# A change to a kernel

A Trainium2 kernel in raw Bass. Each change is traced through the code before it is run; then its result is given, and at the end why.

## The inputs

The reference program's inputs, by name, type and shape:

~~~text
L0_attn_x: float32 [4, 512, 128]
L0_attn_W: float32 [32, 128]
L0_attn_b: float32 [32]
L0_ffn_U1: float32 [128, 32]
L0_ffn_V1: float32 [32, 512]
L0_ffn_b1: float32 [512]
L0_ffn_U2: float32 [512, 32]
L0_ffn_V2: float32 [32, 128]
L0_ffn_b2: float32 [128]
L0_c: float32 [4, 128]
L0_wmod: float32 [128, 768]
L1_attn_Wa: float32 [128, 128]
L1_attn_ba: float32 [128]
L1_attn_Wb: float32 [128, 128]
L1_attn_bb: float32 [128]
L1_attn_Wc: float32 [128, 128]
L1_attn_bc: float32 [128]
L1_ffn_r1_w: float32 [64, 134]
L1_ffn_r1_b: float32 [64]
L1_ffn_r2_w: float32 [32, 64]
L1_ffn_w_up: float32 [32, 512, 128]
L1_ffn_w_down: float32 [32, 128, 256]
L1_ffn_a_up: float32 [16, 256, 128]
L1_ffn_a_down: float32 [16, 128, 128]
L1_c: float32 [4, 128]
L1_wmod: float32 [128, 768]
L2_attn_Wq: float32 [128, 1024]
L2_attn_Wk: float32 [128, 1024]
L2_attn_Wv: float32 [128, 1024]
L2_attn_Wo: float32 [1024, 128]
L2_attn_bo: float32 [128]
L2_ffn_W_r: float32 [128, 128]
L2_ffn_W_k: float32 [128, 128]
L2_ffn_W_v: float32 [128, 128]
L2_ffn_mu_r: float32 [128]
L2_ffn_mu_k: float32 [128]
L2_c: float32 [4, 128]
L2_wmod: float32 [128, 768]
L3_attn_wq: float32 [1024, 128]
L3_attn_wk: float32 [256, 128]
L3_attn_wv: float32 [256, 128]
L3_attn_wo: float32 [128, 1024]
L3_attn_q_norm_w: float32 [64]
L3_attn_k_norm_w: float32 [64]
L3_ffn_wqkv: float32 [2, 128, 1536]
L3_ffn_q_scale: float32 [2, 64]
L3_ffn_k_scale: float32 [2, 64]
L3_ffn_wo: float32 [2, 512, 128]
L3_ffn_ln_g: float32 [2, 128]
L3_ffn_ln_b: float32 [2, 128]
L3_ffn_w1: float32 [2, 128, 682]
L3_ffn_b1: float32 [2, 682]
L3_ffn_w2: float32 [2, 341, 128]
L3_ffn_b2: float32 [2, 128]
L3_c: float32 [4, 128]
L3_wmod: float32 [128, 768]
~~~

## The kernel

This version passes the check below. Parts that the changes do not touch are left out, as marked.

~~~python
from contextlib import ExitStack
import numpy as np
import concourse.bass as bass
from concourse import mybir
F32 = mybir.dt.float32
U32 = mybir.dt.uint32
ALU = mybir.AluOpType
ACT = mybir.ActivationFunctionType
AX_X = mybir.AxisListType.X
C = 128
B = 4
T = 512
# ... lines 13 to 22 left out
E = 32
CAP = int(1.25 * N / E)
# ... lines 25 to 32 left out
HID = int(C * 4 * 2 / 3)
VEC = {}
for _name, _n in (("ffn0_b1", 4), ("ffn0_b2", 1), ("scan_ba", 1), ("scan_bb", 1), ("scan_bc", 1),
# ... lines 36 to 39 left out
    VEC[_name] = (sum(n for _, n in VEC.values()), _n)
NVEC = sum(n for _, n in VEC.values())
def adaln_blocks(nc, d, out):
    ctx = ExitStack()
    with ctx:
# ... lines 45 to 54 left out
        def sem(name):
            if name not in sems:
                sems[name] = ctx.enter_context(nc.semaphore(name))
            return sems[name]
        pair = ctx.enter_context(nc.psum_tensor("pair", [128, 2, 512], F32))
        bank = [pair[:, i, :] for i in range(2)]
# ... lines 61 to 90 left out
        att_mask = sb("att_mask", [128, T])
# ... lines 92 to 116 left out
        def hh(b, lo, n):
            return h[:, b, PAD + lo:PAD + lo + n]
# ... lines 119 to 139 left out
        def ln_centred(pe, k, b):
# ... lines 141 to 147 left out
            if n >= 3:
                pe.wait_ge(sem("ln_normed"), n if 24 <= n < 28 else n - 1 if n >= 30 else n - 2)
# ... lines 150 to 157 left out
        def ln_pe(pe, k, before=None, behind_two=None, behind=None):
            def centred(b):
                if before:
                    before(b)
# ... lines 162 to 177 left out
        def ln_root(act, k, b):
# ... lines 179 to 182 left out
            nc.scalar.activation(ln_log[:, n % 2, :], bank[1 if n >= 28 else 3][:, :], ACT.Ln,
                                 bias=eps_col[:, 0:1]).then_inc(sem("ln_log"), 1)
            act.wait_ge(sem("ln_log"), n + 1)
            if n >= 2:
                act.wait_ge(sem("ln_normed"), n - 1)
            nc.scalar.activation(ln_rstd[:, n % 2, :], ln_log[:, n % 2, :], ACT.Exp, scale=-0.5) \
# ... lines 189 to 198 left out
        def ln_normed(dve, k, b):
# ... lines 200 to 203 left out
            nc.vector.tensor_tensor(ln_norm[:, n % 2, :], ln_bank(n), ln_rstd[:, n % 2, :],
                                    ALU.mult).then_inc(sem("ln_normed"), 1)
        def ln_dve(dve, k, ahead=None):
            for b in range(B):
                if ahead:
                    ahead(b)
                ln_normed(dve, k, b)
        def ln_scaled(pool, k, b):
# ... lines 212 to 214 left out
            pool.wait_ge(sem("ln_normed"), n + 1)
            dst = conv_h[:, T * b:T * b + T] if k == 0 else mlp_in[b] if k >= 8 else hb(b)
            scale, bias = (scale1(k, b), shift(k, b)) if k < 8 else (v("ln_g", k - 8), v("ln_b", k - 8))
            nc.gpsimd.tensor_scalar(dst, ln_norm[:, n % 2, :], scale, bias, ALU.mult, ALU.add) \
# ... lines 219 to 232 left out
        def mod_dve(dve, bank_at, lo, hi):
            raw = bank_at[:, 24 * lo:24 * hi].rearrange("p (l i j b) -> p l i j b", i=2, j=3, b=B)
            into = mod[:, lo:hi, :, :].rearrange("p l (i j) b -> p l i j b", j=3)
            above, below = gate_above[:, lo:hi, :, :], gate_below[:, lo:hi, :, :]
            for l in range(hi - lo):
# ... lines 238 to 240 left out
            for l in range(hi - lo):
# ... lines 242 to 245 left out
            for l in range(hi - lo):
# ... lines 247 to 250 left out
            for l in range(hi - lo):
# ... lines 252 to 269 left out
        def conv_pe(pe):
# ... lines 271 to 277 left out
            pe.wait_ge(sem("ln_normed"), 4)
# ... lines 279 to 295 left out
        def htok_act(act, b, base, source):
            act.wait_ge(sem("htok_raw"), base + b + 1)
            nc.scalar.activation(htok[:, TB * b:TB * b + TB, :],
                                 source[:, :].rearrange("p (i c) -> p i c", i=TB), ACT.Copy) \
              .then_inc(sem("htok_ready"), 1)
        def conv_act(act):
            act.wait_ge(sem("conv_shifted"), 1)
            nc.scalar.activation(logit[:, :, :], logit[:, :, :], ACT.Exp).then_inc(sem("conv_exp"), 1)
# ... lines 304 to 306 left out
            for b in range(B):
                act.wait_ge(sem("conv_band"), 2 * b + 2)
                nc.scalar.activation(bank[4 + b][:, :], zeros[:, :], ACT.Copy).then_inc(sem("pv_zeroed"), 1)
# ... lines 310 to 347 left out
        def lr_pe(pe):
# ... lines 349 to 352 left out
            def up(b):
# ... lines 354 to 356 left out
                for f in range(FB):
                    lo = 32 * f
                    pe.matmul(bank[4 + f][:, :], lr_v1[lo:lo + 32, :], lr_p[lo:lo + 32, b, :],
# ... lines 360 to 379 left out
            pe.wait_ge(sem("ln_normed"), 8)
# ... lines 381 to 387 left out
        def lr_act(act):
            for b in range(B):
                if b >= 2:
                    act.wait_ge(sem("lr_q_raw"), b - 1)
                for f in range(FB):
                    act.wait_ge(sem("up_raw"), FB * b + f + 1)
                    nc.scalar.activation(lr_h[:, b % 2, f, :], bank[4 + f][:, :], ACT.Gelu_apprx_tanh,
                                         bias=v("ffn0_b1", f)).then_inc(sem("up_acted"), 1)
# ... lines 396 to 429 left out
        def scan_pe(pe):
            pe.wait_ge(sem("ln_normed"), 12)
# ... lines 432 to 438 left out
        def scan_act(act):
            for b in range(B):
                if b >= 2:
                    act.wait_ge(sem("x_ready"), 8 + b - 1)
                for i, (dst, f, bias) in enumerate(((scan_a, ACT.Sigmoid, "scan_ba"), (scan_b, ACT.Tanh, "scan_bb"),
                                                    (scan_c, ACT.Sigmoid, "scan_bc"))):
                    act.wait_ge(sem("scan_raw"), 3 * b + i + 1)
                    nc.scalar.activation(dst[:, b % 2, :], scan_banks(b)[i][:, :], f, bias=v(bias)) \
# ... lines 447 to 483 left out
        score = tmp_sb("score", [128, 4, B, E])
# ... lines 485 to 507 left out
        row = tmp_sb("row", [CAP, E])
# ... lines 509 to 534 left out
        def moe_pe(pe):
            pe.wait_ge(sem("moe_loaded"), 112)
            pe.wait_ge(sem("ln_normed"), 16)
# ... lines 538 to 564 left out
            for g in range(4):
                last = pe.transpose(bank[5][:, 128 * g:128 * g + 128],
                                    score[:, g, :, :].rearrange("p j e -> p (j e)"), ident[:, :])
# ... lines 568 to 637 left out
        def moe_act_engine(act):
# ... lines 639 to 644 left out
            for b in range(B):
                act.wait_ge(sem("moe_hid_raw"), b + 1)
                nc.scalar.activation(r_hid[:, b, :], bank[b][0:64, :], ACT.Gelu, bias=v("r1_b")[0:64, :]) \
                  .then_inc(sem("moe_hid_ready"), 1)
            act.wait_ge(sem("moe_shifted"), 1)
            nc.scalar.activation(prob[:, :, :], prob[:, :, :], ACT.Exp).then_inc(sem("moe_acted_on"), 1)
            nc.scalar.preload_act_table(ACT.Silu)
            def turned(g):
                act.wait_ge(sem("xgT_raw"), g + 1)
                nc.scalar.activation(xgT[:, g % 4, :], bank[6 + g % 2][:, 256:256 + 2 * CAP], ACT.Copy) \
# ... lines 655 to 678 left out
        def moe_dve(dve):
# ... lines 680 to 716 left out
            nc.vector.tensor_tensor(score[:, :, :, :].rearrange("p g j e -> p j g e"),
# ... lines 718 to 785 left out
            L(nc.vector.tensor_copy(row[:, :], bank[0][0:CAP, 0:E]))
            L(nc.vector.tensor_tensor(row[:, :], row[:, :], bank[0][0:CAP, E:2 * E], ALU.add))
            nc.vector.tensor_copy(row_from[:, :], row[:, :]).then_inc(sem("moe_rows"), 1)
            L(nc.vector.tensor_scalar(row_none[:, :], row[:, :], 0.0, 4.0 * N, ALU.is_equal, ALU.mult))
            L(nc.vector.tensor_tensor(row[:, :], row[:, :], row_none[:, :], ALU.add))
            nc.vector.tensor_copy(row_to[:, :], row[:, :]).then_inc(sem("moe_rows"), 1)
# ... lines 792 to 838 left out
            sp.wait_ge(sem("htok_ready"), 2 * B)
            for k in range(2):
                sp.dma_start(rows_of(htok_dram, k, 0, TILES), htok[:, :, :]).then_inc(sem("moe_zeroed"), 16)
            sp.wait_ge(sem("moe_best"), 1)
            for j in range(B):
                sp.dma_start(cand[:, j, 0:CAP], best[E * j:E * j + E, :]).then_inc(sem("moe_spread"), 16)
            for u in range(2, 4):
                sp.dma_start(moe_w[u][:, :], d["moe_w"][u, :, :]).then_inc(sem(f"moe_w_loaded{u}"), 16)
            for g in range(4, G):
                sp.wait_ge(sem("moe_y"), g - 3)
                sp.dma_start(moe_w[g % 4][:, :], d["moe_w"][g, :, :]).then_inc(sem(f"moe_w_loaded{g % 4}"), 16)
            for i in range(4):
                sp.wait_ge(sem(f"moe_stored{i}"), 32 * (G // 4))
            for b in range(B):
                for k in range(2):
                    sp.dma_start(y_tok[:, k, TB * b:TB * b + TB, :], rows_of(y_dram, k, TB * b, TB)) \
                      .then_inc(sem(f"rows_loaded{b}"), 16)
        def moe_near_pool(pool):
            pool.wait_ge(sem("moe_loaded"), 112)
            nc.gpsimd.tensor_scalar(r1_z[:, :], r1_z[:, :], 1.0 / C, None, ALU.mult).then_inc(sem("moe_near"), 1)
            for b in range(B):
                pool.wait_ge(sem("moe_magnitude"), b + 1)
                nc.gpsimd.tensor_scalar(near_zero[:, b, :], near_zero[:, b, :], 1e-6, None, ALU.is_lt) \
                  .then_inc(sem("moe_near"), 1)
        def moe_pool(pool):
            def fetch(g):
                for q in range(2):
                    nc.gpsimd.indirect_dma_start(
                        xg[:, g % 8, q, :], None, htok_dram,
                        bass.IndirectOffsetOnAxis(row_from[:, 2 * g + q:2 * g + q + 1], 0)) \
                      .then_inc(sem(f"rows_fetched{g % 4}"), 16)
            pool.wait_ge(sem("moe_zeroed"), 16 * (2 * B + 3))
            pool.wait_ge(sem("moe_rows"), 1)
            for g in range(AHEAD):
                if g >= 4:
                    pool.wait_ge(sem(f"rows_fetched{g % 4}"), 32)
                fetch(g)
            pool.wait_ge(sem("moe_rows"), 2)
            for g in range(G):
                pool.wait_ge(sem("moe_y_read"), g + 1)
                for q in range(2):
                    nc.gpsimd.indirect_dma_start(
                        y_dram, bass.IndirectOffsetOnAxis(row_to[:, 2 * g + q:2 * g + q + 1], 0), y_slot[g % 4][:, q, :],
                        None, bounds_check=2 * N, oob_is_err=False).then_inc(sem(f"moe_stored{g % 4}"), 16)
                if g + AHEAD < G:
                    fetch(g + AHEAD)
# ... lines 885 to 893 stand in the diff
        CHUNK_AT = {c: 128 * (4 * f + i) for f, fill in enumerate(FILLS) for i, c in enumerate(fill)}
        q_rope = [tmp_sb(f"q_rope{i}", [128, T]) for i in range(2)]
        k_rope = [tmp_sb(f"k_rope{i}", [128, T]) for i in range(2)]
        rope_part = [tmp_sb(f"rope_part{i}", [128, T]) for i in range(4)]
        v_tok = [tmp_sb(f"v_tok{i}", [128, TB, 128]) for i in range(3)]
        soft = [tmp_sb(f"soft{i}", [128, 2, 1280]) for i in range(2)]
        softT = tmp_sb("softT", [128, len(FILLS) * 512])
        neg_max = tmp_sb("neg_max", [128, 2, 8])
        exp_sum = tmp_sb("exp_sum", [128, 2, 8])
        exp_inv = tmp_sb("exp_inv", [128, 2, 8])
        head_out = [tmp_sb(f"head_out{i}", [128, T]) for i in range(2)]
# ... lines 905 to 914 stand in the diff
            b, p = divmod(u, PAIRS)
            if piece == 0 and p == 0:
                pe.wait_ge(sem("h_ready"), 16 + b + 1)
            if u or piece:
                pe.wait_ge(sem("proj_read"), 3 * u + piece)
            if piece < 2:
                last = pe.matmul(bank[0][:, :], att_w[:, p, piece, :], hb(b), start=True, stop=True)
            else:
                for t in range(TB):
# ... lines 924 to 953 stand in the diff
            if chunks[0] == 0:
                if u:
                    pe.wait_ge(sem("pair_added"), added(u - 1))
                pe.wait_ge(sem("proj_read"), 3 * u + 3)
            for jc in chunks:
                pe.wait_ge(sem("pt_ready"), 5 * u + (2, 4, 5, 4)[jc])
                for hd in range(2):
                    lo, at = 64 * hd, CHUNK_AT[hd, jc, jc]
                    last = pe.matmul(bank[7][lo:lo + 64, 128 * jc:T], v_tok[u % 3][:, jc, lo:lo + 64],
                                     softT[:, at:at + T - 128 * jc], start=(jc == 0), stop=(jc == 2))
            if jc == 2:
                last.then_inc(sem("pv_raw"), 1)
        def att_output(pe, u):
            pe.wait_ge(sem("pv_read"), u + 1)
            pe.matmul(bank[7][:, :], att_wo[:, u % PAIRS, :], head_out[u % 2][:, :], start=True, stop=True) \
              .then_inc(sem("att_out"), 1)
        def norm4_pe(pe):
            moe_out_pe(pe, 0)
            moe_out_pe(pe, 1)
            ln_centred(pe, 4, 0)
            ln_variance(pe, 4, 0)
            moe_out_pe(pe, 2)
            ln_centred(pe, 4, 1)
            ln_variance(pe, 4, 1)
            moe_out_pe(pe, 3)
            pe.wait_ge(sem("att_w_loaded"), 32)
            att_project(pe, 0, 0)
            ln_centred(pe, 4, 2)
            ln_variance(pe, 4, 2)
            ln_centred(pe, 4, 3)
            att_project(pe, 0, 1)
# ... lines 985 to 1038 stand in the diff
                ln_squared(act, 4, b)
                ln_root(act, 4, b)
        def att_act(act):
            def transposed(u, f):
# ... lines 1043 to 1049 stand in the diff
                if u >= 3:
                    act.wait_ge(sem("pv_raw"), B + u - 2)
# ... lines 1052 to 1088 stand in the diff
            for b in range(3):
                ln_root(act, 5, b)
                if b < 2:
                    ln_squared(act, 5, b + 1)
        def att_rope(dve, u, piece):
            dve.wait_ge(sem("proj_raw"), 3 * u + piece + 1)
            if u:
                dve.wait_ge(sem("roped"), 4 * u - 2 + 2 * piece)
# ... lines 1097 to 1109 stand in the diff
                moe_sums_dve(dve, b)
                moe_add_dve(dve, b - 1)
            ln_normed(dve, 4, 0)
            moe_add_dve(dve, B - 1)
            ln_normed(dve, 4, 1)
            dve.wait_ge(sem("att_tables"), 32)
            att_rope(dve, 0, 0)
            ln_normed(dve, 4, 2)
            att_rope(dve, 0, 1)
            ln_normed(dve, 4, 3)
        def att_dve(dve):
            def inverse(u, half):
# ... lines 1122 to 1132 stand in the diff
            def heads(u):
                dve.wait_ge(sem("pv_raw"), B + u + 1)
                if u >= 2:
                    dve.wait_ge(sem("att_out"), u - 1)
                nc.vector.tensor_copy(head_out[u % 2][:, :], bank[7][:, :]).then_inc(sem("pv_read"), 1)
            def add(u):
                b = u // PAIRS
                if u % PAIRS == 0:
                    dve.wait_ge(sem("h_ready"), 16 + b + 1)
                    nc.vector.tensor_scalar(x[:, b, :], x[:, b, :], gate_bo[:, b:b + 1], None, ALU.add) \
                      .then_inc(sem("pair_added"), 1)
                dve.wait_ge(sem("att_out"), u + 1)
                dve.wait_ge(sem("pair_added"), added(u) - 1)
                nc.vector.scalar_tensor_tensor(x[:, b, :], bank[7][:, :], gate(4, b), x[:, b, :], ALU.mult, ALU.add) \
# ... lines 1147 to 1179 stand in the diff
        def att_pool(pool):
            def rope(u, piece):
                into = (q_rope, k_rope)[piece][u % 2]
                pool.wait_ge(sem("proj_read"), 3 * u + piece + 1)
# ... lines 1184 to 1190 stand in the diff
            ln_scaled(pool, 4, 0)
            ln_scaled(pool, 4, 1)
            pool.wait_ge(sem("att_tables"), 32)
            for u in range(UNITS):
                rope(u, 0)
                rope(u, 1)
                if u == 0:
                    ln_scaled(pool, 4, 2)
                    ln_scaled(pool, 4, 3)
        next_block()
        shifted = tmp_sb("shifted", [C, B, TP])
        scaled_tab = tmp_sb("scaled_tab", [128, 4, T])
        mask_bf = tmp_sb("mask_bf", [128, NBLK * 128], mybir.dt.bfloat16)
        ident_bf = tmp_sb("ident_bf", [128, 128], mybir.dt.bfloat16)
        under.append(scope[0])
        scope[0] = ExitStack()
        mix_move, mix_r = scaled_tab[:, 0:2, :], scaled_tab[:, 2:4, :]
        mix_k, mix_gate = shifted[:, 0:2, PAD:TP], shifted[:, 2:4, PAD:TP]
        mix_below = [zeros[:, :], att_mask[:, :]]
        mix_square = htok[:, 8:16, :].rearrange("p (i t) c -> p i (t c)", i=2)
        def mix_products(pe, b):
            pe.wait_ge(sem("mix_in"), 2 * b + 2)
            if b:
                pe.wait_ge(sem("x_ready"), 16 + b)
            pe.matmul(bank[5][:, :], mix_w[:, 0, :], mix_r[:, b % 2, :], start=True, stop=True) \
              .then_inc(sem("mix_kr"), 1)
            pe.matmul(bank[4][:, :], mix_w[:, 1, :], mix_k[:, b % 2, :], start=True, stop=True) \
              .then_inc(sem("mix_kr"), 1)
        def mix_values(pe, b):
            pe.wait_ge(sem("mix_squared"), b + 1)
            pe.matmul(bank[4][:, :], mix_w[:, 2, :], mix_square[:, b % 2, :], start=True, stop=True) \
              .then_inc(sem("mix_v"), 1)
        def mix_gates(act, b):
            e, below = mix_gate[:, b % 2, :], mix_below[b % 2]
            act.wait_ge(sem("mix_kr"), 2 * b + 1)
            if b >= 2:
                act.wait_ge(sem("x_ready"), 16 + b - 1)
            nc.scalar.activation(e, bank[5][:, :], ACT.Abs).then_inc(sem("mix_gated"), 1)
            act.wait_ge(sem("mix_kr"), 2 * b + 2)
            nc.scalar.activation(mix_square[:, b % 2, :], bank[4][:, :], ACT.Relu).then_inc(sem("mix_relued"), 1)
            act.wait_ge(sem("mix_gated"), 4 * b + 1)
            nc.scalar.activation(e, e, ACT.Exp, scale=-1.0).then_inc(sem("mix_gated"), 1)
            act.wait_ge(sem("mix_gated"), 4 * b + 2)
            nc.scalar.activation(below, e, ACT.Ln, bias=one_col[:, 0:1]).then_inc(sem("mix_gated"), 1)
            act.wait_ge(sem("mix_gated"), 4 * b + 3)
            nc.scalar.activation(below, below, ACT.Exp, scale=-1.0).then_inc(sem("mix_gated"), 1)
# ... lines 1237 to 1276 left out
        def win_alloc(tag, keys):
            return {"keys": keys,
                    "q": [tmp_sb(f"win_q{i}_{tag}", [128, T]) for i in range(2)],
                    "soft": [tmp_sb(f"win_soft{i}_{tag}", [128, NBLK, keys]) for i in range(2)],
                    "softT": tmp_sb(f"win_softT_{tag}", [128, NBLK * 128]),
                    "neg_max": tmp_sb(f"win_neg_max_{tag}", [128, 2, NBLK]),
                    "sum": tmp_sb(f"win_sum_{tag}", [128, 2, NBLK]),
                    "inv": tmp_sb(f"win_inv_{tag}", [128, 2, NBLK]),
                    "out": [tmp_sb(f"win_out{i}_{tag}", [128, T]) for i in range(2)],
# ... lines 1286 to 1290 left out
        def on(W, step, u, *rest):
            if 0 <= u < W.units:
                step(u, *rest)
        def side(hd, half):
            return hd ^ half
        def win_scores(pe, W, a, u, key_parts, mask=None):
            if u:
                pe.wait_ge(sem("win_exp"), W.at("win_exp", u))
            if mask is not None:
                for half in range(2):
                    for hd in range(2):
                        lo, to = 64 * hd, 64 * side(hd, half)
                        pe.matmul(bank[2 + half][to:to + 64, :], ident_bf[lo:lo + 64, lo:lo + 64],
                                  mask[lo:lo + 64, 512 * half:512 * half + 512], start=True, stop=True)
            for k in range(4):
                for n in range(len(key_parts(k))):
                    for half in range(2):
                        j = 4 * half + k
                        at, keys = key_parts(j)[n]
                        for hd in range(2):
                            lo, to = 64 * hd, 64 * side(hd, half)
                            src = keys(lo)
                            last = pe.matmul(bank[2 + half][to:to + 64, 128 * k + at:128 * k + at + src.shape[-1]],
                                             a["q"][u % 2][lo:lo + 64, 64 * j:64 * j + 64], src,
                                             start=mask is None, stop=True, skip_group_check=mask is not None)
            last.then_inc(sem("win_s"), 1)
        def win_transpose(pe, W, a, u, half):
# ... lines 1318 to 1320 left out
            for k in range(4):
                last = pe.transpose(bank[4 + 3 * half][0:a["keys"], 128 * k:128 * k + 128],
                                    a["soft"][u % 2][:, 4 * half + k, :], ident[:, :])
            last.then_inc(sem("win_pt"), 1)
        def win_values(pe, W, a, u, values_of):
            if u:
                pe.wait_ge(sem("pair_added"), W.at("pair_added", u))
            for half in range(2):
                pe.wait_ge(sem("win_pt_read"), W.at("win_pt_read", u, half + 1))
                for j in range(4 * half, 4 * half + 4):
                    for hd in range(2):
                        lo, at = 64 * hd, 128 * j + 64 * side(hd, half)
                        last = pe.matmul(bank[6][lo:lo + 64, 64 * j:64 * j + 64], values_of(u, j)[:, lo:lo + 64],
                                         a["softT"][0:a["keys"], at:at + 64], start=True, stop=True)
# ... lines 1335 to 1338 left out
        def win_exps(act, W, a, u, half, rq=None):
            act.wait_ge(sem("win_max"), W.at("win_max", u, half + 1))
            for k in range(4):
                j = 4 * half + k
                nc.scalar.activation(a["soft"][u % 2][:, j, :], bank[2 + half][:, 128 * k:128 * k + a["keys"]], ACT.Exp,
                                     bias=a["neg_max"][:, u % 2, j:j + 1],
                                     scale=1.0 if rq is None else rq[:, u % 2, j:j + 1]).then_inc(sem("win_exp"), 1)
        def win_transposed(act, W, a, u, half):
# ... lines 1347 to 1349 left out
            nc.scalar.activation(a["softT"][0:a["keys"], 512 * half:512 * half + 512], bank[4 + 3 * half][0:a["keys"], :],
                                 ACT.Copy).then_inc(sem("win_pt_read"), 1)
        def win_tiles(a, half):
            return bank[2 + half][:, :].rearrange("p (j k) -> p j k", j=4)[:, :, 0:a["keys"]]
        def win_sums(dve, W, a, u, half):
            js = slice(4 * half, 4 * half + 4)
            dve.wait_ge(sem("win_exp"), W.at("win_exp", u, 4 * half + 4))
            nc.vector.tensor_reduce(a["sum"][:, u % 2, js], a["soft"][u % 2][:, js, :], AX_X, ALU.add) \
# ... lines 1358 to 1371 left out
        def win_divide(pool, W, a, u, half):
            js = slice(4 * half, 4 * half + 4)
            pool.wait_ge(sem("win_inv"), W.at("win_inv", u, half + 1))
            nc.gpsimd.tensor_tensor(a["soft"][u % 2][:, js, :], a["soft"][u % 2][:, js, :],
                                    a["inv"][:, u % 2, js].unsqueeze(2).to_broadcast([128, 4, a["keys"]]), ALU.mult) \
# ... lines 1377 to 1419 left out
        def kv_root(act, j):
            act.wait_ge(sem("kv_ssq"), j + 1)
            nc.scalar.activation(kv_log[:, j % 2, :], bank[3][:, :], ACT.Ln, bias=rms_eps[:, 0:1],
                                 scale=1.0 / 64).then_inc(sem("kv_logged"), 1)
# ... lines 1424 to 1426 left out
            nc.scalar.activation(kv_rs[:, j % 2, :], kv_log[:, j % 2, :], ACT.Exp, scale=-0.5) \
              .then_inc(sem("kv_rs_ready"), 1)
        def kv_take(act, f):
            act.wait_ge(sem("kv_v_raw"), f + 1)
            nc.scalar.activation(kv_v[f // 4][0:SHORT, 2 * (f % 4):2 * (f % 4) + 2, :],
                                 bank[(7, 1)[f % 2]][0:SHORT, :].rearrange("p (i c) -> p i c", i=2), ACT.Copy) \
# ... lines 1433 to 1437 left out
        def mid_pe(pe):
            pe.wait_ge(sem("early_loaded"), 96)
            pe.wait_ge(sem("pt_ready"), 5 * UNITS)
            for s in range(B + 2):
                mix, norm, j, f = s < B, 1 <= s <= B, 2 * (s - 2), 4 * (s - 2)
# ... lines 1443 to 1446 left out
                if norm:
# ... lines 1448 to 1461 left out
                if norm:
# ... lines 1463 to 1469 left out
        def mid_act(act):
            for s in range(B + 2):
                mix, norm, j, f = s < B, 1 <= s <= B, 2 * (s - 2), 4 * (s - 2)
# ... lines 1473 to 1477 left out
                if norm:
# ... lines 1479 to 1485 left out
                if norm:
# ... lines 1487 to 1491 left out
        def mid_dve(dve):
# ... lines 1493 to 1495 left out
            for s in range(B + 2):
# ... lines 1497 to 1500 left out
                if s == 0:
                    ln_normed(dve, 5, 3)
                if s >= 2:
                    kv_scale(dve, 2 * (s - 2))
                if 1 <= s <= B:
                    ln_normed(dve, 6, s - 1)
# ... lines 1507 to 1522 left out
        def alibi_pe(pe):
            pe.wait_ge(sem("ln_normed"), 28)
            pe.wait_ge(sem("x_ready"), 20)
            W, a = W6, A6
            def key_parts(u):
                b, p = divmod(u, PAIRS)
                return lambda j: [(0, lambda lo: kv_k[p % 2][lo:lo + 64, b, 64 * j + 128 - SHORT:64 * j + 128])]
            def project(u):
# ... lines 1531 to 1547 left out
            def transpose(u, half):
                win_transpose(pe, W, a, u, half)
            def values(u):
                win_values(pe, W, a, u, lambda u, j: kv_v[u // PAIRS][0:SHORT, j, 128 * (u % 2):128 * (u % 2) + 128])
            def output(u):
                win_output(pe, W, a, u, alibi_wo[:, u % PAIRS, :])
            for s in slots(W):
# ... lines 1555 to 1567 left out
                on(W, project, s + 3)
                on(W, values, s)
# ... lines 1570 to 1578 left out
        def alibi_act(act):
# ... lines 1580 to 1586 left out
            def log(u):
                act.wait_ge(sem("win_ssq"), W.at("win_ssq", u, 1))
                nc.scalar.activation(a["log"][:, 0, :], bank[1][:, :], ACT.Ln, bias=rms_eps[:, 0:1],
                                     scale=1.0 / 64).then_inc(sem("win_log"), 1)
            def root(u):
# ... lines 1592 to 1594 left out
                nc.scalar.activation(a["rs"][:, 0, :], a["log"][:, 0, :], ACT.Exp, scale=-0.5) \
# ... lines 1596 to 1620 left out
        def alibi_dve(dve):
# ... lines 1622 to 1625 left out
            def bias(u, half):
# ... lines 1627 to 1630 left out
            def maxes(u, half):
                dve.wait_ge(sem("win_biased"), W.at("win_biased", u, half + 1))
                nc.vector.tensor_reduce(a["neg_max"][:, u % 2, 4 * half:4 * half + 4], win_tiles(a, half), AX_X, ALU.max,
# ... lines 1634 to 1647 left out
            def inverse(u, half):
                win_inverse(dve, W, a, u, half)
            for s in slots(W):
                left = W.units - s
                on(W, heads, s - 1)
                if left < 2:
                    ln_normed(dve, 7, 1 - left)
                on(W, bias, s + 1, 0)
                on(W, maxes, s + 1, 0)
                on(W, bias, s + 1, 1)
# ... lines 1658 to 1661 left out
                on(W, inverse, s + 1, 0)
                on(W, sums, s + 1, 1)
                on(W, inverse, s + 1, 1)
            for b in range(B):
                if b >= 2:
                    ln_normed(dve, 7, b)
# ... lines 1668 to 1708 left out
        def local_pe(pe, l):
            W, a = layers[l], A7
            def tokens(b, lo, n):
                return shifted[:, b, PAD + lo:PAD + lo + n]
            def key_parts(u):
                k = win_k[u % 2]
                def parts(j):
                    if j % 2:
                        return [(0, lambda lo: k[lo:lo + 64, 64 * j:64 * j + 128])]
                    return [(0, lambda lo: k[lo:lo + 64, PAD + 64 * j:PAD + 64 * j + 64]),
                            (64, lambda lo: k[lo:lo + 64, 64 * j:64 * j + 64])]
                return parts
            def project(u, piece):
                b, p = divmod(u, LP)
# ... lines 1723 to 1729 left out
                elif piece == 0:
                    pe.wait_ge(sem("ln_normed"), 31)
                if piece == 1 and u:
                    pe.wait_ge(sem("win_v_read"), W.at("win_v_read", u))
                elif piece == 1:
                    pe.wait_ge(sem("ln_normed"), 32 + 4 * l)
# ... lines 1736 to 1744 left out
            def query_sums(u):
# ... lines 1746 to 1749 left out
                for k in range(4):
                    for half in range(2):
                        for hd in range(2):
                            lo, to, j = 64 * hd, 64 * side(hd, half), 4 * half + k
                            last = pe.matmul(bank[half][to:to + 64, k:k + 1], a["sq"][lo:lo + 64, 0, 64 * j:64 * j + 64],
                                             head_sum[lo:lo + 64, lo:lo + 1], start=True, stop=True)
# ... lines 1756 to 1770 left out
            def transpose(u, half):
                win_transpose(pe, W, a, u, half)
            def values(u):
                if l and u == 0:
                    pe.wait_ge(sem("mlp_added"), B)
                win_values(pe, W, a, u, values_of)
# ... lines 1777 to 1779 left out
            for s in slots(W):
# ... lines 1781 to 1783 left out
                on(W, project, s + 2, 1)
# ... lines 1785 to 1796 left out
                on(W, project, s + 2, 2)
                on(W, project, s + 3, 0)
                on(W, values, s)
# ... lines 1800 to 1804 left out
        def local_act(act, l):
# ... lines 1806 to 1813 left out
            def query_log(u):
# ... lines 1815 to 1817 left out
                nc.scalar.activation(log_q[:, :, :], pair[:, :, 0:NBLK // 2], ACT.Ln, bias=tiny[:, 0:1],
                                     scale=2.0 ** 30).then_inc(sem("win_log"), 1)
            def query_root(u):
# ... lines 1821 to 1823 left out
                nc.scalar.activation(rs_q[:, :], log_q[:, :, :].rearrange("p h k -> p (h k)"), ACT.Exp, scale=-0.5,
                                     bias=ln_clip[:, 0:1]).then_inc(sem("win_rs"), 1)
            def key_log(u):
                act.wait_ge(sem("win_ssq"), W.at("win_ssq", u, 2))
                nc.scalar.activation(a["log"][:, 1, :], bank[1][:, :], ACT.Ln, bias=tiny[:, 0:1], scale=2.0 ** 30) \
                  .then_inc(sem("win_log"), 1)
            def key_root(u):
# ... lines 1831 to 1833 left out
                nc.scalar.activation(a["rs"][:, 1, :], a["log"][:, 1, :], ACT.Exp, scale=-0.5, bias=ln_clip[:, 0:1]) \
                  .then_inc(sem("win_rs"), 1)
            def take_values(u):
# ... lines 1837 to 1840 left out
                nc.scalar.activation(v_odd[u % 3][:, :, :], tiles, ACT.Copy)
                nc.scalar.activation(v_even[u % 3][0:64, :, :], tiles[0:64, :, :], ACT.Copy)
                nc.scalar.activation(v_even[u % 3][64:128, 1:, :], tiles[64:128, 0:TB - 1, :], ACT.Copy) \
# ... lines 1844 to 1872 left out
        def local_dve(dve, l):
# ... lines 1874 to 1884 left out
            def scaled_maxes(u, half):
# ... lines 1886 to 1888 left out
                nc.vector.tensor_tensor(a["neg_max"][:, u % 2, js], raw_max[:, u % 2, js], rq[:, u % 2, js], ALU.mult) \
# ... lines 1890 to 1903 left out
            def inverse(u, half):
                win_inverse(dve, W, a, u, half)
            for s in slots(W):
# ... lines 1907 to 1910 left out
                if left < 2:
                    ln_normed(dve, k, 1 - left)
# ... lines 1913 to 1920 left out
                on(W, inverse, s + 1, 0)
                on(W, sums, s + 1, 1)
                on(W, inverse, s + 1, 1)
# ... lines 1924 to 1926 left out
            ln_normed(dve, k, 2)
            ln_normed(dve, k, 3)
        def local_pool(pool, l):
# ... lines 1930 to 1940 left out
            def scale(u):
# ... lines 1942 to 1947 left out
            for s in slots(W):
# ... lines 1949 to 1952 left out
                on(W, scale, s + 2)
# ... lines 1954 to 1961 left out
        def prefetch_sp(sp):
            sp.wait_ge(sem("att_out"), UNITS)
# ... lines 1964 to 1975 left out
        def mlp_pe(pe, l):
            def up(f):
                b, c = divmod(f, 3)
# ... lines 1979 to 1983 left out
                for half in range(2):
                    lo = HID * half + 128 * c
                    last = pe.matmul(up_bank(f, half)[0:n, :], w1[:, l, lo:lo + n], mlp_in[b], start=True, stop=True)
                last.then_inc(sem("up_raw"), 1)
            def down(f):
                b, c = divmod(f, 3)
                n = min(128, HID - 128 * c)
                pe.wait_ge(sem("mlp_hidden"), 12 * l + f + 1)
                if c == 0 and b == 0:
                    pe.wait_ge(sem("ln_normed"), 4 * (8 + l) + 3)
# ... lines 1994 to 2007 left out
        def mlp_act(act, l):
            for f in range(12 * l, 12 * l + 12):
# ... lines 2010 to 2014 left out
                nc.scalar.activation(mlp_gelu[f % 2][0:n, :], up_bank(f, 1)[0:n, :], ACT.Gelu,
                                     bias=v("b1g", 3 * l + c)[0:n, :]).then_inc(sem("up_acted"), 1)
# ... lines 2017 to 2040 left out
        def _(sp):
# ... lines 2042 to 2068 left out
            sp.dma_start(att_mask[:, :], d["att_mask"]).then_inc(sem("att_tables"), 16)
# ... lines 2070 to 2078 left out
        def _(pool):
# ... lines 2080 to 2103 left out
        def _(act):
# ... lines 2105 to 2122 left out
        def _(dve):
# ... lines 2124 to 2155 left out
        def _(pe):
# ... lines 2157 to 2180 left out
def _layouts(a):
# ... lines 2182 to 2189 left out
    def put(name, *cols):
        for i, col in enumerate(cols):
            vec[:len(col), VEC[name][0] + i] = col
# ... lines 2193 to 2252 left out
    d["att_mask"] = np.where(np.arange(T)[None, :] - 384 <= np.arange(128)[:, None], 0.0, -1e30).astype(f)
# ... lines 2254 to 2279 left out
    sc = base[:, None] ** ((t[None, :].astype(np.float64) - T // 2) / 32.0)
    cos, sin, sc = (np.tile(np.repeat(t, 2, 0), (2, 1)) for t in (np.cos(ang), np.sin(ang), sc))
    sin = sin * np.where(p % 2 == 0, -1.0, 1.0)[:, None]
    d["qk_tab"] = np.stack([8 * cos * sc, 8 * sin * sc, cos / sc, sin / sc], 1).astype(f)
# ... lines 2284 to 2297 left out
~~~

## The check

Each version is built for the chip and then run in the instruction-level simulator with its race detector on. The run must end, and the outputs must be finite and agree with the reference within bounds. A version can fail by a data race, a semaphore race, a deadlock, NaN or inf, wrong values, a read of memory that it has not written, or a refusal by the build. The simulator fills memory that was never written with NaN and refuses most reads of bytes that still belong to an earlier tile.

## Change 1, to the kernel above

~~~diff
--- before.py
+++ after.py
@@ -885,9 +885,9 @@
         next_block()
         UNITS = B * PAIRS
         TILE_AT = [64 * t * (t + 1) for t in range(TB)]
-        STEPS = [[(3, 0)], [(2, 0), (0, 384)], [(1, 0)]]
-        STEP_END = [2, 6, 8]
-        TILE_ORDER = [t for step in STEPS for t, _ in step]
+        SCORE_ORDER = [(3, 0), (3, 1), (1, 0), (1, 1), (2, 0), (0, 0), (2, 1), (0, 1)]
+        BANK_MAXED = {(3, 0): 1, (3, 1): 2, (1, 0): 4, (1, 1): 4, (2, 0): 6, (0, 0): 6, (2, 1): 8, (0, 1): 8}
+        TILES_RAW = {3: 1, 1: 2, 2: 2, 0: 2}
         FILLS = [[(0, 0, t) for t in range(4)], [(1, 0, t) for t in range(4)],
                  [(0, 1, 1), (0, 1, 2), (0, 1, 3), (0, 3, 3)], [(1, 1, 1), (1, 1, 2), (1, 1, 3), (1, 3, 3)],
                  [(0, 2, 2), (0, 2, 3), (1, 2, 2), (1, 2, 3)]]
@@ -905,10 +905,11 @@
         gate_bo = tmp_sb("gate_bo", [128, B])
         def keys(t):
             return 128 * (t + 1)
-        def score_bank(u, s, hd):
-            return bank[1 + 2 * ((3 * u + s) % 2) + hd]
+        def score_at(t, hd):
+            at, col = {3: (1 + hd, 0), 1: (5, 256 * hd), 2: (3 + hd, 0), 0: (3 + hd, 384)}[t]
+            return bank[at][:, col:col + keys(t)]
         def stat_at(t, hd):
-            return 2 * TILE_ORDER.index(t) + hd
+            return SCORE_ORDER.index((t, hd))
         def added(u):
             return u + 1 + u // PAIRS + 1
         def att_project(pe, u, piece):
@@ -924,30 +925,36 @@
                     last = pe.matmul(bank[0][:, 128 * t:128 * t + 128], hh(b, 128 * t, 128), att_w[:, p, 2, :],
                                      start=True, stop=True)
             last.then_inc(sem("proj_raw"), 1)
-        def att_scores(pe, u, s):
-            if s == 0:
-                pe.wait_ge(sem("roped"), 4 * u + 4)
-                if u == 0:
-                    pe.wait_ge(sem("ln_normed"), 20)
-            if 3 * u + s >= 2:
-                before, step = divmod(3 * u + s - 2, 3)
-                pe.wait_ge(sem("s_exp"), 8 * before + STEP_END[step])
-            for t, at in STEPS[s]:
-                for hd in range(2):
-                    lo = 64 * hd
-                    last = pe.matmul(score_bank(u, s, hd)[:, at:at + keys(t)],
-                                     q_rope[u % 2][lo:lo + 64, 128 * t:128 * t + 128],
-                                     k_rope[u % 2][lo:lo + 64, 0:keys(t)], start=True, stop=True)
-            last.then_inc(sem("s_raw"), 1)
+        def att_scores(pe, u):
+            def product(hd, t, lo=0, hi=None):
+                hi, row = hi or keys(t), 64 * hd
+                return pe.matmul(score_at(t, hd)[:, lo:hi], q_rope[u % 2][row:row + 64, 128 * t:128 * t + 128],
+                                 k_rope[u % 2][row:row + 64, lo:hi], start=True, stop=True)
+            pe.wait_ge(sem("roped"), 4 * u + 4)
+            if u == 0:
+                pe.wait_ge(sem("ln_normed"), 20)
+            else:
+                pe.wait_ge(sem("s_exp"), 8 * u)
+            product(0, 2, 0, 256)
+            product(1, 1).then_inc(sem("s_shared"), 1)
+            product(0, 3)
+            product(1, 3).then_inc(sem("s_raw"), 1)
+            product(0, 2, 256, 384)
+            product(1, 2, 256, 384)
+            product(0, 0)
+            product(1, 0)
+            pe.wait_ge(sem("s_shared"), u + 1)
+            product(0, 1)
+            product(1, 2, 0, 256).then_inc(sem("s_raw"), 1)
         def att_transpose(pe, u, f):
             if f < 2:
                 pe.wait_ge(sem("p_normed"), u + 1)
                 pe.wait_ge(sem("p_normed_act"), 2 * u + f + 1)
-            if 5 * u + f >= 2:
-                pe.wait_ge(sem("pt_ready"), 5 * u + f - 1)
+            if 5 * u + f >= 1:
+                pe.wait_ge(sem("pt_ready"), 5 * u + f)
             for i, (hd, jc, t) in enumerate(FILLS[f]):
                 at = TILE_AT[t] + 128 * jc
-                last = pe.transpose(bank[5 + (5 * u + f) % 2][:, 128 * i:128 * i + 128],
+                last = pe.transpose(bank[6][:, 128 * i:128 * i + 128],
                                     soft[u % 2][:, hd, at:at + 128], ident[:, :])
             last.then_inc(sem("pt_raw"), 1)
         def att_values(pe, u, chunks):
@@ -985,54 +992,47 @@
             ln_variance(pe, 4, 3)
         def att_pe(pe):
             for u in range(-2, UNITS + 1):
-                score, project, work, out = 0 <= u + 1 < UNITS, u + 2 < UNITS, 0 <= u < UNITS, u >= 1
+                score, project, work, out = 0 <= u + 1 < UNITS, u + 3 < UNITS, 0 <= u < UNITS, u >= 1
                 if score:
-                    att_scores(pe, u + 1, 0)
-                if project and u > -2:
-                    att_project(pe, u + 2, 0)
-                if score:
-                    att_scores(pe, u + 1, 1)
+                    att_scores(pe, u + 1)
                 if work:
                     att_transpose(pe, u, 0)
-                    att_transpose(pe, u, 1)
+                if u + 2 < UNITS:
+                    att_project(pe, u + 2, 2)
                 if u == UNITS - 1:
                     pe.wait_ge(sem("s_exp"), 8 * UNITS)
                     ln_variance(pe, 5, 0)
                 if u == UNITS:
                     ln_centred(pe, 5, 2)
+                if work:
+                    att_transpose(pe, u, 1)
+                if project:
+                    att_project(pe, u + 3, 0)
+                if work:
+                    att_transpose(pe, u, 2)
                 if out:
                     att_output(pe, u - 1)
                 if u == UNITS - 1:
                     ln_centred(pe, 5, 1)
                 if work:
-                    att_transpose(pe, u, 2)
-                if project and u > -2:
-                    att_project(pe, u + 2, 1)
-                if score:
-                    att_scores(pe, u + 1, 2)
+                    att_transpose(pe, u, 3)
+                if project:
+                    att_project(pe, u + 3, 1)
                 if work:
-                    att_transpose(pe, u, 3)
                     att_transpose(pe, u, 4)
-                    att_values(pe, u, (0,))
-                if project:
-                    att_project(pe, u + 2, 2)
-                if work:
-                    att_values(pe, u, (1, 3, 2))
+                    att_values(pe, u, (0, 1, 3, 2))
                 if u == UNITS - 2:
                     pe.wait_ge(sem("proj_read"), 3 * UNITS)
                     ln_centred(pe, 5, 0)
                 if u == UNITS - 1:
                     ln_variance(pe, 5, 1)
             ln_variance(pe, 5, 2)
-        def att_exps(act, u, s, hd):
-            par = u % 2
-            act.wait_ge(sem("s_max"), 8 * u + STEP_END[s] - (0 if hd else len(STEPS[s])))
-            for t, at in STEPS[s]:
-                n = stat_at(t, hd)
-                nc.scalar.activation(soft[par][:, hd, TILE_AT[t]:TILE_AT[t] + keys(t)],
-                                     score_bank(u, s, hd)[:, at:at + keys(t)], ACT.Exp, scale=-1.0,
-                                     bias=neg_max[:, par, n:n + 1], accum_out=exp_sum[:, par, n:n + 1]) \
-                  .then_inc(sem("s_exp"), 1)
+        def att_exp(act, u, t, hd):
+            par, n = u % 2, stat_at(t, hd)
+            act.wait_ge(sem("s_max"), 8 * u + BANK_MAXED[t, hd])
+            nc.scalar.activation(soft[par][:, hd, TILE_AT[t]:TILE_AT[t] + keys(t)], score_at(t, hd), ACT.Exp, scale=-1.0,
+                                 bias=neg_max[:, par, n:n + 1], accum_out=exp_sum[:, par, n:n + 1]) \
+              .then_inc(sem("s_exp"), 1)
         def norm4_act(act):
             nc.scalar.preload_act_table_set("natural_log_exp_and_others")
             for b in range(B):
@@ -1043,7 +1043,7 @@
                 if f == 0 and u:
                     act.wait_ge(sem("pv_raw"), B + u)
                 act.wait_ge(sem("pt_raw"), 5 * u + f + 1)
-                nc.scalar.activation(softT[:, 512 * f:512 * f + 512], bank[5 + (5 * u + f) % 2][:, :], ACT.Copy) \
+                nc.scalar.activation(softT[:, 512 * f:512 * f + 512], bank[6][:, :], ACT.Copy) \
                   .then_inc(sem("pt_ready"), 1)
             def values(u):
                 act.wait_ge(sem("proj_raw"), 3 * u + 3)
@@ -1052,37 +1052,40 @@
                 nc.scalar.activation(v_tok[u % 3][:, :, :], bank[0][:, :].rearrange("p (i c) -> p i c", i=TB),
                                      ACT.Copy).then_inc(sem("proj_read"), 1)
             def norm(u, hd, t):
-                act.wait_ge(sem("s_inv"), 2 * u + 1)
+                act.wait_ge(sem("s_inv"), 2 * u + (1 if t == 3 else 2))
                 n = stat_at(t, hd)
                 p = soft[u % 2][:, hd, TILE_AT[t]:TILE_AT[t] + keys(t)]
                 return nc.scalar.activation(p, p, ACT.Copy, scale=exp_inv[:, u % 2, n:n + 1])
             for u in range(-2, UNITS + 1):
-                score, project, work = 0 <= u + 1 < UNITS, u + 2 < UNITS, 0 <= u < UNITS
+                score, work = 0 <= u + 1 < UNITS, 0 <= u < UNITS
                 if score:
-                    att_exps(act, u + 1, 0, 0)
-                    att_exps(act, u + 1, 0, 1)
+                    att_exp(act, u + 1, 3, 0)
+                    att_exp(act, u + 1, 3, 1)
                 if work:
                     transposed(u, 0)
+                if u + 2 < UNITS:
+                    values(u + 2)
+                if score:
+                    att_exp(act, u + 1, 1, 0)
+                if work:
                     transposed(u, 1)
                 if score:
-                    att_exps(act, u + 1, 1, 0)
+                    att_exp(act, u + 1, 1, 1)
                 if work:
                     transposed(u, 2)
                 if score:
-                    att_exps(act, u + 1, 1, 1)
+                    att_exp(act, u + 1, 2, 0)
+                    att_exp(act, u + 1, 0, 0)
                 if work:
                     transposed(u, 3)
                 if score:
-                    att_exps(act, u + 1, 2, 0)
-                    att_exps(act, u + 1, 2, 1)
+                    att_exp(act, u + 1, 2, 1)
+                    att_exp(act, u + 1, 0, 1)
                 if work:
                     transposed(u, 4)
                 if score:
+                    norm(u + 1, 1, 3)
                     norm(u + 1, 0, 2).then_inc(sem("p_normed_act"), 1)
-                if project:
-                    values(u + 2)
-                if score:
-                    norm(u + 1, 1, 3)
                     norm(u + 1, 1, 2).then_inc(sem("p_normed_act"), 1)
                 if u == UNITS - 2:
                     ln_squared(act, 5, 0)
@@ -1097,13 +1100,11 @@
             nc.vector.tensor_tensor(rope_part[2 * piece][:, :], bank[0][:, :], rope_tab[:, 2 * piece, :], ALU.mult)
             nc.vector.stream_shuffle(rope_part[2 * piece + 1][:, :], bank[0][:, :], SWAP) \
               .then_inc(sem("proj_read"), 1)
-        def att_maxes(dve, u, s, hd):
-            dve.wait_ge(sem("s_raw"), 3 * u + s + 1)
-            for t, at in STEPS[s]:
-                n = stat_at(t, hd)
-                sc = score_bank(u, s, hd)[:, at:at + keys(t)]
-                nc.vector.tensor_tensor_reduce(sc, sc, att_mask[:, T - keys(t):T], -1.0, 3e38, ALU.add, ALU.min,
-                                               neg_max[:, u % 2, n:n + 1]).then_inc(sem("s_max"), 1)
+        def att_max(dve, u, t, hd):
+            n, sc = stat_at(t, hd), score_at(t, hd)
+            dve.wait_ge(sem("s_raw"), 2 * u + TILES_RAW[t])
+            nc.vector.tensor_tensor_reduce(sc, sc, att_mask[:, T - keys(t):T], -1.0, 3e38, ALU.add, ALU.min,
+                                           neg_max[:, u % 2, n:n + 1]).then_inc(sem("s_max"), 1)
         def norm4_dve(dve):
             moe_sums_dve(dve, 0)
             for b in range(1, B):
@@ -1122,11 +1123,11 @@
                 par = u % 2
                 if u >= 2 and half == 0:
                     dve.wait_ge(sem("p_normed_act"), 2 * u - 2)
-                dve.wait_ge(sem("s_exp"), 8 * u + STEP_END[1 + half])
+                dve.wait_ge(sem("s_exp"), 8 * u + 4 * half + 4)
                 nc.vector.reciprocal(exp_inv[:, par, 4 * half:4 * half + 4], exp_sum[:, par, 4 * half:4 * half + 4]) \
                   .then_inc(sem("s_inv"), 1)
             def norm(u, hd, t):
-                dve.wait_ge(sem("s_inv"), 2 * u + (1 if t >= 2 else 2))
+                dve.wait_ge(sem("s_inv"), 2 * u + (1 if t in (1, 3) else 2))
                 n = stat_at(t, hd)
                 p = soft[u % 2][:, hd, TILE_AT[t]:TILE_AT[t] + keys(t)]
                 return nc.vector.tensor_scalar(p, p, exp_inv[:, u % 2, n:n + 1], None, ALU.mult)
@@ -1147,33 +1148,30 @@
                   .then_inc(sem("pair_added"), 1)
             link(dve, "dve", nc.vector.tensor_scalar(gate_bo[:, :], mod[:, 2, 2, :], v("attn2_bo"), None, ALU.mult))
             for u in range(-2, UNITS + 1):
-                score, project, out = 0 <= u + 1 < UNITS, u + 2 < UNITS, u >= 1
+                score, project, out = 0 <= u + 1 < UNITS, u + 3 < UNITS, u >= 1
                 if out:
                     heads(u - 1)
                 if u == UNITS:
                     ln_normed(dve, 5, 0)
                 if score:
-                    att_maxes(dve, u + 1, 0, 0)
-                    att_maxes(dve, u + 1, 0, 1)
-                if project and u > -2:
-                    att_rope(dve, u + 2, 0)
+                    for t, hd in SCORE_ORDER:
+                        att_max(dve, u + 1, t, hd)
+                if project:
+                    att_rope(dve, u + 3, 0)
                 if score:
-                    att_maxes(dve, u + 1, 1, 0)
-                    att_maxes(dve, u + 1, 1, 1)
+                    inverse(u + 1, 0)
                 if out:
                     add(u - 1)
-                if project and u > -2:
-                    att_rope(dve, u + 2, 1)
                 if score:
-                    inverse(u + 1, 0)
-                    att_maxes(dve, u + 1, 2, 0)
-                    att_maxes(dve, u + 1, 2, 1)
                     norm(u + 1, 0, 3)
+                    norm(u + 1, 1, 1)
+                    norm(u + 1, 0, 1)
+                if project:
+                    att_rope(dve, u + 3, 1)
+                if score:
                     inverse(u + 1, 1)
                     norm(u + 1, 0, 0)
-                    norm(u + 1, 1, 1)
-                    norm(u + 1, 1, 0)
-                    norm(u + 1, 0, 1).then_inc(sem("p_normed"), 1)
+                    norm(u + 1, 1, 0).then_inc(sem("p_normed"), 1)
             ln_normed(dve, 5, 1)
             mix_inputs(dve, 0)
             ln_normed(dve, 5, 2)
@@ -1184,7 +1182,7 @@
                 nc.gpsimd.tensor_tensor(rope_part[2 * piece + 1][:, :], rope_part[2 * piece + 1][:, :],
                                         rope_tab[:, 2 * piece + 1, :], ALU.mult).then_inc(sem("roped"), 1)
                 if u >= 2:
-                    pool.wait_ge(sem("s_raw"), 3 * u - 3)
+                    pool.wait_ge(sem("s_raw"), 2 * u - 2)
                 pool.wait_ge(sem("roped"), 4 * u + 2 * piece + 1)
                 nc.gpsimd.tensor_tensor(into[:, :], rope_part[2 * piece][:, :], rope_part[2 * piece + 1][:, :],
                                         ALU.add).then_inc(sem("roped"), 1)
~~~

### Trace

1. The diff, hunk by hunk.
- Constants: `STEPS`, `STEP_END`, `TILE_ORDER` give way to `SCORE_ORDER`, `BANK_MAXED`, `TILES_RAW`.
- `score_at`: tile 3 in bank 1+hd, tile 1 in bank 5 at column 256*hd, tiles 2 and 0 in bank 3+hd at columns 0 and 384. `stat_at` renumbers the columns of `neg_max`, `exp_sum` and `exp_inv`.
- `att_scores`: one call per unit, new semaphore `s_shared`, two `s_raw` per unit.
- `att_transpose`: bank 6 only, wait `pt_ready` 5u+f.
- `att_pe`: new order; pieces 0 and 1 are projected three units ahead, piece 2 two ahead.
- ACT: `att_exp` per tile, copies from bank 6, `values` earlier, `norm` waits by tile, norm(1,3) earlier.
- DVE: `att_max`, `inverse` thresholds, norm order, `att_rope(u + 3)`.
- Pool: `s_raw` wait becomes 2u-2.

2. Can two score tiles overlap in a bank? Tile 3 has 512 columns and fills banks 1 and 2. Tile 1 has 256 columns: hd 0 takes 0:256 and hd 1 takes 256:512 of bank 5. Tile 2 takes 0:384 and tile 0 takes 384:512 of bank 3 or 4. No overlap and no output crosses a bank. Tile 2 is made from 0:256 and 256:384, which cover it. Each product has `start=True, stop=True`, so clearing written-bits elsewhere in the bank leaves data intact, and nothing accumulates.

3. Do two row tiles write one bank together? The Trainium skill's PSUM page says that writes from different row tiles of one tiling mode into one bank × quadrant collide. hd 0 uses rows 0-63, hd 1 rows 64-127.
Issue order: (0,2) bank 3; (1,1) bank 5; (0,3) bank 1; (1,3) bank 2; (0,2) bank 3; (1,2) bank 4; (0,0) bank 3; (1,0) bank 4; then (0,1) bank 5 and (1,2) bank 4. Bank 3 sees only hd 0, bank 4 only hd 1. Bank 5 sees both, and `pe.wait_ge(sem("s_shared"), u + 1)` stands before (0,1). The increment is on product (1,1) itself, once per unit: 1 at unit 0, 2 at unit 1. The shared bank is ordered.

4. Reads of the scores. `s_raw` reaches 2u+1 on (1,3), issued after (0,3); the TensorE page states that matmuls complete in program order, so banks 1 and 2 are complete. It reaches 2u+2 on the last product. `TILES_RAW` gives 1 for tile 3 and 2 for the others. While DVE reads banks 1 and 2, PE writes only 3, 4 and 5.

5. ACT against DVE on one bank. `s_max` counts follow `SCORE_ORDER`: (3,0)=1, (3,1)=2, (1,0)=3, (1,1)=4, (2,0)=5, (0,0)=6, (2,1)=7, (0,1)=8. Bank 5 is finished at 4, bank 3 at 6, bank 4 at 8. `BANK_MAXED` holds exactly those, so ACT enters a bank only after DVE leaves it.
For the next unit, PE waits `s_exp` 8u before its first product; all eight exps of unit u-1 are then done, and each followed its max. That closes reuse of banks 1 to 5.

6. First use of bank 5 by scores(0): could a MoE step still hold it? The wait is `ln_normed` 20, reached by `ln_normed(dve, 4, 3)`, which follows all `moe_sums_dve` and `moe_add_dve` on DVE. The bank choices of `moe_out_pe` are left out, but their consumers have finished by that count.

7. Statistics. ACT exps run (3,0),(3,1),(1,0),(1,1),(2,0),(0,0),(2,1),(0,1), the same as `SCORE_ORDER`. `inverse(u,0)` waits 8u+4 and reads columns 0:4, tiles 3 and 1. `inverse(u,1)` waits 8u+8 for columns 4:8. DVE `norm` waits `s_inv` 2u+1 for t in (1,3), else 2u+2. ACT waits 2u+1 for tile 3 and 2u+2 for tile 2. Both match the halves.
The reuse wait `p_normed_act` 2u-2 covers both counted norms of unit u-2, and norm(1,3) now precedes them on ACT's strict FIFO.

8. Are all tiles normalised before transposes? DVE does (0,3),(1,1),(0,1),(0,0),(1,0), with `p_normed` on the last. ACT does (1,3), (0,2) with the first count, (1,2) with the second. FILLS[0] needs hd 0 tiles 0 to 3: three from DVE plus (0,2), count 2u+1. FILLS[1] needs hd 1 tiles: (1,1),(1,0) from DVE, (1,3),(1,2) from ACT, count 2u+2. Later fills come after. Complete.

9. Bank 6. T(u,f) waits `pt_ready` 5u+f: T(0,1) waits 1, T(1,0) waits 5, T(2,3) waits 13. Every earlier copy is done. ACT overwrites `softT` for f=0 after `pv_raw` B+u, thus after values(u-1). `soft[(u+1)%2]` is rewritten after transposed(u-1,4), which awaited all five fills.

10. Projection order on bank 0. norm4 gives (0,0),(0,1). At u=-2: (0,2),(1,0),(1,1). At u=-1: (1,2),(2,0),(2,1). At u=0: (2,2),(3,0),(3,1). Last: (UNITS-1,2) at u=UNITS-3. Each waits `proj_read` 3u+piece, so the counts from DVE and ACT cannot interchange. The DVE readers are rope(1) at -2, rope(2) at -1; ACT reads values(0), values(1). All match.

11. Rope buffers. `att_rope(1,0)` waits `roped` 2 and (1,1) waits 4, when rope(0,·) has finished. Pool rope(2) waits `s_raw` 2, the end of scores(0), before writing `q_rope[0]`; rope(3) waits 4. `v_tok[(u+2)%3]` is that of unit u-1, and `pv_raw` B+u says values(u-1) finished.

12. Is there a cycle? Middle trip u.
- PE scores(u+1) needs the exps of u, from the previous trip.
- T0 leads to ACT copy 0; project(u+2,2) needs rope(u+2,1) from trip u-1; values(u+2) then frees project(u+3,0).
- DVE has run every max, so rope(u+3,0) can follow. Its `roped` 4u+10 needs rope(u+2,0), hence `s_raw` 2u+2 from scores(u), the previous trip.
- `inverse(u+1,0)` needs exp (1,1), which follows copy 1; T1 precedes project(u+3,0).
- Output(u-1) follows T2, needing only heads(u-1), first on DVE. add(u-1) then frees values(u).
- rope(u+3,1) needs project(u+3,1) after T3, which needs copy 2. ACT issues that before waiting for `s_inv`.
No edge returns to a later instruction.
First trips: project(2,0) at u=-1 needs values(1) after exps (0,3,·), which need only scores(0).

13. Tail. `ln_centred(pe, 5, 0)` waits `proj_read` 3*UNITS, met by values(UNITS-1) at trip UNITS-3. `ln_variance(5,0)` waits `s_exp` 8*UNITS before bank 3. At UNITS-1 the remaining attention traffic is in banks 6 and 7. `ln_bank` is left out; banks 0 to 5 are free of scores there. `mid_pe` waits `pt_ready` 5*UNITS before bank 5 is reused. Any other users of the renamed tables or of `s_raw` in left-out lines cannot be checked.

14. Weighing. No printed count or bank fails. The riskiest new access is product (0,1) into bank 5 beside (1,1) from the other row tile, closed by the `s_shared` wait. The second is the single transpose bank, closed by `pt_ready` 5u+f. The forecast is that the version passes.

Verdict before the run: it passes the check (chance of passing: 90 in 100).

### Result

The version passed the check. It also gave the right result on a Trainium2 chip.

## Why change 1 passed

A near version failed with a data race:

~~~text
PsumBankConflict: PSUM bank conflict (core 0): PE WRITE(bank5) and the earlier PE WRITE(bank5) both use PSUM bank 5, partitions 0-31, and nothing orders them: the earlier instruction is PE instruction #615 and engine PE is only synchronized with PE instructions through #610. PSUM collision: two Tensor Engine matmuls from different row tiles (stationary operands at SBUF partitions 64 and 0, tiling mode 64x128) write the same PSUM bank quadrant (partitions 0-127 and 0-127) without ordering. The PE array runs different row tiles of one tiling mode concurrently; on trn2 this is NRT error 1004 (PSUM_COLLISION) at 4 or more fp32 columns per matmul and silently wrong sums at 1-2 columns.
[cut]
~~~

From that version to this one (the hunks that bear on the fault; 3 others are left out):

~~~diff
--- before.py
+++ after.py
@@ -935,17 +935,16 @@
                 pe.wait_ge(sem("ln_normed"), 20)
             else:
-                pe.wait_ge(sem("s_exp"), 8 * u - 6)
+                pe.wait_ge(sem("s_exp"), 8 * u)
+            product(0, 2, 0, 256)
+            product(1, 1).then_inc(sem("s_shared"), 1)
             product(0, 3)
             product(1, 3).then_inc(sem("s_raw"), 1)
-            if u:
-                pe.wait_ge(sem("s_exp"), 8 * u)
-            product(0, 2, 0, 256)
-            product(1, 1)
-            product(0, 1)
-            product(1, 2, 0, 256).then_inc(sem("s_raw"), 1)
             product(0, 2, 256, 384)
             product(1, 2, 256, 384)
             product(0, 0)
-            product(1, 0).then_inc(sem("s_raw"), 1)
+            product(1, 0)
+            pe.wait_ge(sem("s_shared"), u + 1)
+            product(0, 1)
+            product(1, 2, 0, 256).then_inc(sem("s_raw"), 1)
         def att_transpose(pe, u, f):
             if f < 2:
~~~

The riskiest place is bank 5, which `score_at` gives to tile 1 of both heads. Head 1 takes its stationary operand from partition 64 and head 0 from partition 0, so two row tiles write one bank. Separate column halves do not help.

The deciding rule is in the message and on the Trainium skill's PSUM page: writes from different row tiles of one tiling mode into one bank quadrant must be synchronised. Queue order is not enough.

The near version issued `product(1, 1)` and then `product(0, 1)` with nothing between. Its message reports bank 5, stationary partitions 64 and 0, earlier instruction #615, and synchronisation only through #610. It does not name source lines, so this pair is the likely one.

The passing version puts `.then_inc(sem("s_shared"), 1)` on `product(1, 1)` and `pe.wait_ge(sem("s_shared"), u + 1)` before `product(0, 1)`. One increment per unit makes u + 1 exact. Six other products stand between the two, so the wait probably costs little (not run).

Across units, `pe.wait_ge(sem("s_exp"), 8 * u)` orders the next `product(1, 1)` after the previous unit's readers of bank 5. Banks 3 and 4 each serve one head. Before the change `score_bank` gave each head its own bank, which protected the scores there. The version also gave the right result on the chip.

The trace in hindsight. Step 3 decided it: it found bank 5 as the one score bank written by both row tiles and closed it with the `s_shared` wait and its count.

Step 4 has a false phrase: "PE writes only 3, 4 and 5". After `att_scores`, PE goes on to bank 6 (`att_transpose`) and bank 0 (`att_project`), and DVE's maxes of tile 3 may still be running. What holds is that PE does not return to banks 1 and 2 for scores before `s_exp` 8u.

The other printed counts stand when recounted. Step 6 rested on the left-out banks of `moe_out_pe`, and step 13 on the left-out `ln_bank` and tail users. The passing check settles those handovers and the cycle question of step 12 for the simulator; the chip result shows only correct output.

To carry over. When a change lets matmuls of one tiling mode whose operands start at different row partitions write one PSUM bank quadrant, check for a semaphore wait or an explicit drain between the two writes, even in disjoint columns on the same queue, and recount a wait's target for each unit.
